# A change to a kernel

A Trainium2 kernel in raw Bass. Each change is traced through the code before it is run; then its result is given, and at the end why.

## The inputs

The reference program's inputs, by name, type and shape:

~~~text
x: float32 [1, 256, 512]
ctx_2048: float32 [1, 4096, 512]
L0_xattn_wq: float32 [512, 2048]
L0_xattn_wk: float32 [512, 512]
L0_xattn_wv: float32 [512, 512]
L0_xattn_wo: float32 [2048, 512]
L0_xattn_wk_ctx: float32 [512, 512]
L0_xattn_wv_ctx: float32 [512, 512]
L0_xattn_q_norm_w: float32 [128]
L0_xattn_k_norm_w: float32 [128]
L0_attn_W_in: float32 [2320, 512]
L0_attn_conv_w: float32 [1280, 4]
L0_attn_conv_b: float32 [1280]
L0_attn_dt_bias: float32 [16]
L0_attn_A_log: float32 [16]
L0_attn_D: float32 [16]
L0_attn_norm_weight: float32 [1024]
L0_attn_W_out: float32 [512, 1024]
L0_ffn_gate_w: float32 [512, 32]
L0_ffn_wg: float32 [32, 512, 192]
L0_ffn_wu: float32 [32, 512, 192]
L0_ffn_wd: float32 [32, 192, 512]
L0_ffn_sg: float32 [512, 384]
L0_ffn_su: float32 [512, 384]
L0_ffn_sd: float32 [384, 512]
~~~

## The kernel

This version passes the check below. Parts that the changes do not touch are left out, as marked.

~~~python
import numpy as np
import concourse.bass as bass
from concourse import mybir
F32 = mybir.dt.float32
F32R = mybir.dt.float32r
ALU = mybir.AluOpType
ACT = mybir.ActivationFunctionType
AX = mybir.AxisListType.X
P = 128
L, DM = 256, 512
TT = L // P
KD = DM // P
# ... lines 13 to 16 left out
REP = NH // NKV
TK = TC + L
KTILES = TK // P
NPAIR = KTILES // 2
CH = 512
NCHK = TC // CH + 1
# ... lines 23 to 27 left out
PIECE = 1024
# ... lines 29 to 34 left out
NEXP = 4
EXP_STEP = 1024
# ... lines 37 to 40 left out
DI, NS, MH, MP = 1024, 128, 16, 64
DX = DI + 2 * NS
DCONV = 4
PAD = DCONV - 1
NCT = DX // P
PAIRS = (8, 0, 2, 4, 6)
NE, FE, TOPK, FS = 32, 192, 6, 384
# ... lines 48 to 59 left out
    def take(self, name, shape, dtype=F32, parts=P):
        n = 4 * int(np.prod(shape))
        n = (n + 31) // 32 * 32
        assert self.used + n <= self.size, (name, self.used, n, self.size)
        t = self.nc.alloc_sbuf_tensor_at(name, [parts, *shape], dtype, offset=self.base + self.used)
        self.used += n
        return t
# ... lines 67 to 72 left out
    def wait_ge(self, sem, value):
        if self.seen.get(sem.name, 0) < value:
            self.seen[sem.name] = value
            self.e.wait_ge(sem, value)
class Plan:
# ... lines 78 to 122 left out
    def add(self, h, qt, c, bank=None):
        bank = self.next_bank() if bank is None else bank
# ... lines 125 to 151 left out
def build_program(nc, t):
    from contextlib import ExitStack
    ctx = ExitStack()
    with ctx:
        def sem(name):
            return ctx.enter_context(nc.semaphore(name))
# ... lines 158 to 165 left out
        bank = [ctx.enter_context(nc.psum_tensor(f"bank{i}", [P, 512], F32)) for i in range(8)]
# ... lines 167 to 169 left out
        keep = region["keep"]
        x_sb = keep.take("x_sb", [TT, DM])
        ident = keep.take("ident", [P])
# ... lines 173 to 176 left out
        stats = keep.take("stats", [TT, 6])
        moments = keep.take("moments", [TT, 2])
# ... lines 179 to 187 left out
        gate_w = keep.take("gate_w", [KD, NE])
# ... lines 189 to 235 left out
        w_xb = sp_.take("w_xb", [KD, 2 * NS + MH])
# ... lines 237 to 240 left out
        w_z = w_in.take("w_z", [KD, DI])
        w_xa = w_in.take("w_xa", [KD, DI])
        x_pad = m23.take("x_pad", [NCT, PAD + L])
        xc = m23.take("xc", [NCT, L])
        gate = m23.take("gate", [TT, DI])
        mv = region["s01"].again()
        w_out = mv.take("w_out", [DI // P, DM])
        decays = [mv.take(f"decays{i}", [MH, P]) for i in range(2)]
        mp = region["pt"].again()
        xdt = [mp.take(f"xdt{i}", [MH, MP]) for i in range(2)]
        state = mp.take("state", [DI])
        y = Region(nc, region["q"].base + 24576, 8192).take("y", [TT, DI])
        xD = Region(nc, region["v"].base + 24576, 8192).take("xD", [TT, DI])
        xds = Region(nc, region["k"].base + 5 * 6144, 4096).take("xds", [DI])
        ms = Region(nc, region["v"].base + 32768, 2048)
# ... lines 256 to 261 stand in the diff
        b_nat = keep.take("b_nat", [NS])
        junk = Region(nc, m23.base, 4096).take("junk", [DI])
        yT = Region(nc, m23.base + 4096, 8192).take("yT", [DI // P, L])
        ysum = keep.take("ysum", [TT, 1])
        yrs = keep.take("yrs", [TT, 1])
# ... lines 267 to 270 left out
        e_hl = [reg.take(f"e_hl{i}", [2, 3, 512], F32R) for i, reg in enumerate([hq, hq, hs, hs, fs])]
        over_xc = Region(nc, m23.base + 14464, 10240)
        fn = over_xc.take("fn", [TT, DM])
        fT = over_xc.take("fT", [KD, L])
        over_gate = Region(nc, m23.base + 24704, 8192)
        fT_parts = over_gate.take("fT_parts", [2, KD, L], F32R)
        fT_hl = [fT_parts[:, 0], fT_parts[:, 1]]
        comb = region["s01"].again().take("comb", [NE, L])
# ... lines 279 to 285 left out
        scores_x = fs.take("scores_x", [TT, NE + 2])
        replaced = fs.take("replaced", [TT, NE + 2])
        top = fs.take("top", [TT, 8])
        cw = fs.take("cw", [TT, NE])
        csum = fs.take("csum", [TT, 1])
        crec = fs.take("crec", [TT, 1])
        cT = fs.take("cT", [L], parts=NE)
        consts = sem("consts")
        ln_stat, ln_rstd, ln_out, ln_turned = sem("ln_stat"), sem("ln_rstd"), sem("ln_out"), sem("ln_turned")
        w_ctx_in = wo_in = [sem(f"in_w_ctx_then_wo{k}") for k in range(KD)]
        first_in = [sem(f"in_first_then_e{s}") for s in range(BT)]
        ctx_in = [sem(f"in_ctx_then_e{i}") for i in range(NCR)]
        x_in, sides_in, w_raw_in = sem("in_x"), sem("in_sides"), sem("in_w_raw")
        k_out, v_out = [sem(f"out_k{i}") for i in range(2)], [sem(f"out_v{i}") for i in range(2)]
        self_out = sem("out_self")
        k_in, v_in = [sem(f"in_k{i}_then_comb") for i in range(NPIECE)], [sem(f"in_v{i}_then_comb") for i in range(NPIECE)]
        small_in, w_xb_in = sem("in_small"), sem("in_w_xb")
        w_xa_in, w_z_in, w_out_in = sem("in_w_xa"), sem("in_w_z"), sem("in_w_out")
        e_in, c_out = ctx_in + first_in, sem("out_c")
        comb_in, comb_total = (k_in + v_in)[:NE // 4], 16 * NKV
        ctx_total = [16 * (NBATCH // NCR)] * NCR + [16] * BT
        out_sent = sem("out_x")
        wc_hi, wc_lo, ctx_hi, ctx_lo, ctx_proj = sem("wc_hi"), sem("wc_lo"), sem("ctx_hi"), sem("ctx_lo"), sem("ctx_proj")
        ksq_done, kssq_done, krs_done, kn_done = sem("ksq"), sem("kssq"), sem("krs"), sem("kn")
        v_hi, v_lo, k_turned, ks_hi, ks_lo, k_tail = sem("v_hi"), sem("v_lo"), sem("k_turned"), sem("ks_hi"), sem("ks_lo"), sem("k_tail")
        w_hi, w_lo, xnT_hi, xnT_lo, rope_done = sem("w_hi"), sem("w_lo"), sem("xnT_hi"), sem("xnT_lo"), sem("rope_done")
        own_proj, own_sq, own_ssq, own_rs, own_nm, own_rot = (sem("own_" + n) for n in ("proj", "sq", "ssq", "rs", "nm", "rot"))
        own_turned, own_hi, own_lo, vself_hi, vself_lo = (sem("own_" + n) for n in ("turned", "hi", "lo", "vhi", "vlo"))
        scored, maxed, nmax, expd, pturned = sem("scored"), sem("maxed"), sem("nmax"), sem("expd"), sem("pturned")
        p_hi, p_lo, pv, inv, spread, rden_done = sem("p_hi"), sem("p_lo"), sem("pv"), sem("inv"), sem("spread"), sem("rden_done")
        ho_sum = sem("ho_sum")
        ho, oT_hi, oT_lo = sem("ho"), sem("oT_hi"), sem("oT_lo")
        wo_hi_done, wo_lo_d, wo_lo_p, wo_done, x1 = sem("wo_hi_done"), sem("wo_lo_dve"), sem("wo_lo_pool"), sem("wo_done"), sem("x1")
        uT_done, ea_done, pads_w_out, zp, gated_z = (sem(n) for n in ("uT_done", "ea_done", "pads_w_out", "zp", "gated_z"))
# ... lines 320 to 325 stand in the diff
        gate_copied, gate_sum, up_copied, up_sum = sem("gate_copied"), sem("gate_sum"), sem("up_copied"), sem("up_sum")
        e_hi, e_lo, upped, silu, weighted, prod, act_hi, act_lo, downed, last_down, o_done = (
            sem(n) for n in ("e_hi", "e_lo", "upped", "silu", "weighted", "prod", "act_hi", "act_lo", "downed", "last_down", "o_done"))
        def own_index(n):
            return n if n < TT else n - TT
# ... lines 331 to 344 left out
                port.wait_ge(rden_done, prev[1] + 1)
        H15 = NH - 1
        BANK_X = {(0, 0): 2, (0, 1): 5, (1, 0): 7, (1, 1): 4}
        BANK_DEC = {(0, 0): (1, 3), (0, 1): (4, 6), (1, 0): (5, 1), (1, 1): (7, 0)}
        BANK_Y = {(0, 0): 3, (0, 1): 6, (1, 0): 6, (1, 1): 7}
        GATE_UP = ((0, 1), (2, 3), (6, 7))
        NUM = {(0, 0): 0, (0, 1): 1, (1, 0): 2, (1, 1): 3}
        v_, ex_, den2_, s_, s2_, ac_, rl_, dt_, dA_ = (d[:, :, :] for d in dtb)
        def pe_program(e):
            pe = Port(e)
            def three(dst, lhs, rhs, first=True, last=True):
                for m, (a, w) in enumerate(PRODUCTS):
                    done = e.matmul(dst, lhs(a), rhs(w), start=first and m == 0, stop=last and m == 2)
                return done
            def turn_rows(n, tt, src):
                b = 6 + tt
                for k in range(KD):
                    done = e.transpose(bank[b][:, k * P:(k + 1) * P], src[:, tt, k * P:(k + 1) * P], ident[:, :])
                done.then_inc(ln_turned, 1)
            def project(i):
# ... lines 365 to 368 left out
                for k in range(KD):
                    for n, (a, w) in enumerate(PRODUCTS):
# ... lines 371 to 407 left out
            for i in range(NT):
# ... lines 409 to 416 left out
                n, half = step_of(i)
# ... lines 418 to 421 left out
            def score(s):
                h, qt, c, b = plan.chunks[s]
                g, lo = h // REP, c * CH
# ... lines 425 to 569 left out
            for tt in range(TT):
                b, span = 6 + tt, slice(tt * P, (tt + 1) * P)
# ... lines 572 to 574 left out
            pe.wait_ge(xpad_done, 4)
            e.transpose(bank[0][:, 0:P], xc[:, 8, 0:P], ident[:, :]).then_inc(gm_bt, 1)
            def x_rows(tt, c, bank_sem, bank_count):
                b, span = BANK_X[tt, c], slice(tt * P, (tt + 1) * P)
                pe.wait_ge(xc_done, 6 + 4 * c)
                pe.wait_ge(bank_sem, bank_count)
                for i in range(4):
                    done = e.transpose(bank[b][:, i * P:(i + 1) * P], xc[:, 4 * c + i, span], ident[:, :])
                done.then_inc(xt, 1)
            def decay_rows(tt, c, q, bank_sem, bank_count):
                b, h0 = BANK_DEC[tt, c][q], 8 * c + 4 * q
                pe.wait_ge(cs_done, 1)
                pe.wait_ge(bank_sem, bank_count)
                for i in range(4):
                    done = e.transpose(bank[b][:, i * P:(i + 1) * P], cs[:, tt, h0 + i:h0 + i + 1].to_broadcast([P, P]), ident[:, :])
                done.then_inc(drow, 1)
            def y_rows(tt, c, bank_sem, bank_count):
                b = BANK_Y[tt, c]
                pe.wait_ge(dmask, NUM[tt, c] + 1)
                pe.wait_ge(xr, 2 * NUM[tt, c] + 1)
                pe.wait_ge(bank_sem, bank_count)
                for i in range(8):
                    h = 8 * c + i
# ... lines 598 to 606 stand in the diff
            x_rows(1, 0, gq, 2)
# ... lines 608 to 614 stand in the diff
            decay_rows(1, 0, 1, dsub_d, 1)
            y_rows(0, 0, dsub_a, 1)
            x_rows(1, 1, dsub_d, 2)
# ... lines 618 to 629 stand in the diff
                pe.wait_ge(bank_sem, bank_count)
# ... lines 631 to 680 stand in the diff
                                 start=k == 0, stop=False)
                        done = e.matmul(bank[b][:, 0:L], w[:, 1, m, k * P:(k + 1) * P], fT_parts[:, 0, k, :], start=False, stop=k == KD - 1)
                    done.then_inc(upped, 1)
            def down(j):
# ... lines 685 to 691 stand in the diff
                    if j == NFT - 1:
                        done.then_inc(last_down, 1)
# ... lines 694 to 707 stand in the diff
            for j in range(NFT - DOWN_LAG, NFT):
                down(j)
# ... lines 710 to 718 stand in the diff
                e.tensor_scalar(write_to[:, tt, :], x_sb[:, tt, :], moments[:, tt, 0:1], rstd[:, tt, :], ALU.subtract, ALU.mult).then_inc(ln_out, 1)
            def rest_of_k(i):
                slot, s, tb = (i // BT) % 2, i % BT, 4 + i % 2
                dve.wait_ge(ks_hi, i + 1)
                hi_at, lo_at = (k_stage[slot][:, :, j, s * P:(s + 1) * P] for j in range(2))
                e.scalar_tensor_tensor(out=lo_at, in0=bank[tb][:, :].rearrange("p (g t) -> p g t", g=NKV), scalar=k_w[:, 0:1], in1=hi_at,
                                       op0=ALU.mult, op1=ALU.subtract).then_inc(ks_lo, 1)
            def after(i):
# ... lines 727 to 730 left out
                e.tensor_scalar(k_ssq[z][:, :], k_ssq[z][:, :], 1.0 / HD, 1e-6, ALU.mult, ALU.add).then_inc(kssq_done, 1)
                dve.wait_ge(v_hi, i + 1)
                e.tensor_tensor(v_stage[slot][:, :, 1, s, :], bank[2 + z][:, :].rearrange("p (g d) -> p g d", g=NKV), v_stage[slot][:, :, 0, s, :],
                                ALU.subtract).then_inc(v_lo, 1)
                dve.wait_ge(krs_done, i + 1)
                e.tensor_tensor(heads(k_normed[z][:, :]), heads(bank[z][:, :]), per_head(k_rs[z][:, :]), ALU.mult).then_inc(kn_done, 1)
            def split_w(c):
                if c < NW:
                    z = c % 2
                    dve.wait_ge(w_hi, c + 1)
                    e.tensor_tensor(w_hl[z][:, 1], w_raw[:, :, :], w_hl[z][:, 0], ALU.subtract).then_inc(w_lo, 1)
            def own_split(n):
# ... lines 743 to 746 left out
                src = bank[7][:, :].rearrange("p (h t) -> p h t", h=4)
                hi, lo = (k_self[0][:, :, to], k_self[1][:, :, to]) if c == 0 else (qT[j][:, 4 * (c - 2):4 * (c - 1), to] for j in range(2))
# ... lines 749 to 775 left out
            for i in range(NT):
# ... lines 777 to 790 left out
                n, half = step_of(i)
# ... lines 792 to 797 left out
            def evict(s):
                h, qt, c, b = plan.chunks[s]
                row, lo = 2 * (h % 2) + qt, c * CH
# ... lines 801 to 817 left out
            def maximum(h, qt):
                row, m = 2 * (h % 2) + qt, 2 * h + qt
# ... lines 820 to 879 left out
            bias = dt_bias[:, :].unsqueeze(1).to_broadcast([P, TT, MH])
# ... lines 881 to 886 left out
            def softplus_steps():
# ... lines 888 to 901 left out
                yield e.scalar_tensor_tensor(out=ac_, in0=ac_, scalar=1.0, in1=s_, op0=ALU.add, op1=ALU.mult).then_inc(dtc, 1)
                yield e.tensor_scalar(rl_, v_, 0.0, None, ALU.max).then_inc(dtc, 1)
                dve.wait_ge(dtc, 16)
                yield e.scalar_tensor_tensor(out=dt_, in0=ac_, scalar=2.0, in1=rl_, op0=ALU.mult, op1=ALU.add).then_inc(dtc, 1)
                dve.wait_ge(dtc, 17)
                dve.wait_ge(ea_done, 1)
                yield e.scalar_tensor_tensor(out=dA_, in0=dt_, scalar=-1.0, in1=ea2, op0=ALU.mult, op1=ALU.mult).then_inc(dtc, 1)
            softplus = softplus_steps()
            for n, lo in enumerate(PAIRS):
                dve.wait_ge(xpad_done, n + 1)
                dve.wait_ge(pads_w_out, 1)
                for j in range(DCONV):
                    for i in range(2):
                        ct, z = lo + i, 2 * (n % 2) + i
                        if j == 0:
                            if n >= 2:
                                dve.wait_ge(xc_done, 2 * (n - 2) + i + 1)
                            e.tensor_scalar(conv_acc[z][:, :], x_pad[:, ct, 0:L], conv_w[:, ct, 0:1], None, ALU.mult).then_inc(conv, 1)
                        else:
                            dve.wait_ge(conv, 8 * n + 2 * (j - 1) + i + 1)
                            e.scalar_tensor_tensor(out=conv_acc[z][:, :], in0=x_pad[:, ct, j:j + L], scalar=conv_w[:, ct, j:j + 1], in1=conv_acc[z][:, :],
# ... lines 923 to 932 stand in the diff
            def x_rows(tt, c):
                b, hh, cc = BANK_X[tt, c], slice(8 * c, 8 * c + 8), slice(c * 512, (c + 1) * 512)
                src = bank[b][:, :].rearrange("p (h d) -> p h d", h=8)
                dve.wait_ge(xt, NUM[tt, c] + 1)
                dve.wait_ge(dtc, 17)
                e.tensor_tensor(xdt[tt][:, hh, :], src, dtb[7][:, tt, hh].unsqueeze(2).to_broadcast([P, 8, MP]), ALU.mult).then_inc(xr, 1)
                dve.wait_ge(xp, 5)
                e.tensor_tensor(xD[:, tt, cc].rearrange("p (h d) -> p h d", h=8), src, d_all[:, hh].unsqueeze(2).to_broadcast([P, 8, MP]),
                                ALU.mult).then_inc(xr, 1)
            def decay_rows(tt, c):
# ... lines 943 to 951 stand in the diff
                dve.wait_ge(gq, tt + 1)
                e.tensor_tensor(decays[tt][:, hh, :], decays[tt][:, hh, :], g_m[tt][:, :].unsqueeze(1).to_broadcast([P, 8, P]), ALU.mult).then_inc(dmask, 1)
            def y_rows(tt, c):
                b, cc, n = BANK_Y[tt, c], slice(c * 512, (c + 1) * 512), NUM[tt, c]
                dve.wait_ge(ydiag, n + 1)
                if tt:
                    dve.wait_ge(xD1, c + 1)
                else:
                    dve.wait_ge(xr, 2 * n + 2)
                e.tensor_tensor(y[:, tt, cc], bank[b][:, :], xD[:, tt, cc], ALU.add).then_inc(yrow, 1)
# ... lines 962 to 990 stand in the diff
            decay_rows(1, 0)
            mask_rows(0, 1)
            y_rows(0, 0)
# ... lines 994 to 1014 stand in the diff
                e.tensor_tensor(dst[:, 1], src[:, :, :], dst[:, 0], ALU.subtract).then_inc(e_lo, 1)
# ... lines 1016 to 1023 stand in the diff
            rest_of_e(0)
# ... lines 1025 to 1033 stand in the diff
                e.max(top[:, tt, :], scores_x[:, tt, :]).then_inc(topk, 1)
            for tt in range(TT):
                dve.wait_ge(topk, 1 + tt)
                e.tensor_copy(top[:, tt, TOPK:8], scores_x[:, tt, NE:NE + 2]).then_inc(topk, 1)
            for tt in range(TT):
                dve.wait_ge(topk, 3 + tt)
                e.match_replace(replaced[:, tt, :], top[:, tt, :], scores_x[:, tt, :], -4.0).then_inc(topk, 1)
            for tt in range(TT):
                dve.wait_ge(topk, 5 + tt)
                e.tensor_scalar(replaced[:, tt, 0:NE], replaced[:, tt, 0:NE], -3.0, None, ALU.is_lt).then_inc(topk, 1)
            for tt in range(TT):
                dve.wait_ge(topk, 7 + tt)
                e.tensor_tensor(cw[:, tt, :], replaced[:, tt, 0:NE], scores_x[:, tt, 0:NE], ALU.mult).then_inc(topk, 1)
            for tt in range(TT):
                dve.wait_ge(topk, 9 + tt)
                e.reduce_sum(csum[:, tt, :], cw[:, tt, :], AX).then_inc(topk, 1)
            for tt in range(TT):
                dve.wait_ge(topk, 11 + tt)
                e.tensor_scalar(csum[:, tt, :], csum[:, tt, :], 1e-20, None, ALU.add).then_inc(topk, 1)
            for tt in range(TT):
                dve.wait_ge(topk, 13 + tt)
                e.reciprocal(crec[:, tt, :], csum[:, tt, :]).then_inc(topk, 1)
# ... lines 1056 to 1058 left out
            def sum_gate(j):
# ... lines 1060 to 1063 left out
                e.tensor_tensor(hid[z][0][:, :], gate_2[z][:, :], bank[GATE_UP[j % 3][0]][:, 0:L], ALU.add).then_inc(gate_sum, 1)
            def sum_up(j):
# ... lines 1066 to 1069 left out
                e.tensor_tensor(up_w[z][:, :], up_2[z][:, :], bank[GATE_UP[j % 3][1]][:, 0:L], ALU.add).then_inc(up_sum, 1)
            def gate_up(j):
# ... lines 1072 to 1075 left out
                    dve.wait_ge(silu, j + 1)
                dve.wait_ge(up_sum, j + 1)
                if j >= 2:
                    dve.wait_ge(act_lo, j - 1)
                e.tensor_tensor(hid[z][1][:, :], hid[z][0][:, :], up_w[z][:, :], ALU.mult).then_inc(prod, 1)
# ... lines 1081 to 1087 stand in the diff
                    rest_of_act(j - 1)
                sum_up(j)
# ... lines 1090 to 1096 stand in the diff
            for tt in range(TT):
                dve.wait_ge(last_down, tt + 1)
                e.tensor_tensor(fn[:, tt, :], x_sb[:, tt, :], bank[4 + tt][:, :], ALU.add).then_inc(o_done, 1)
        def act_program(e):
            act = Port(e)
            def split_ctx(i):
# ... lines 1103 to 1109 left out
                e.copy(ctx_hl[z][:, 0], ctx_raw[b % NCR][:, s]).then_inc(ctx_hi, 1)
            def main_of_k(i):
# ... lines 1112 to 1117 left out
                e.activation(k_stage[slot][:, :, 0, s * P:(s + 1) * P], bank[tb][:, :].rearrange("p (g t) -> p g t", g=NKV), ACT.Copy,
                             scale=k_w[:, 0:1]).then_inc(ks_hi, 1)
# ... lines 1120 to 1162 left out
            for i in range(NT):
# ... lines 1164 to 1174 left out
                n, half = step_of(i)
# ... lines 1176 to 1186 left out
            def exponential(p):
                h, qt, i = plan.parts[p]
                row, z = 2 * (h % 2) + qt, h % 2
                lo, hi = i * EXP_STEP, (i + 1) * EXP_STEP if i < NEXP - 1 else (NCHK - 1) * CH + keys_of(qt, NCHK - 1)
# ... lines 1191 to 1205 left out
            for h in range(NH):
                z = h % 2
                for kk in range(NPAIR):
# ... lines 1209 to 1219 left out
                    e.copy(ring[:, 0, :], bank[tb][:, :]).then_inc(p_hi, 1)
# ... lines 1221 to 1224 left out
                    if kk == SPREAD_AT:
                        act.wait_ge(spread, h + 1)
                        e.copy(rden_all[z][:, :], bank[plan.spread_bank[h]][:, 0:L]).then_inc(rden_done, 1)
# ... lines 1228 to 1233 left out
            e.activation(ea[:, :], a_log[:, :], ACT.Exp).then_inc(ea_done, 1)
            for tt in range(TT):
                act.wait_ge(ln_turned, 3 + tt)
                e.copy(uT[:, :, tt * P:(tt + 1) * P], bank[6 + tt][:, :].rearrange("p (k t) -> p k t", k=KD)).then_inc(uT_done, 1)
            act.wait_ge(dtc, 2)
            e.activation(ex_, ac_, ACT.Exp, scale=-1.0).then_inc(dt_exp, 1)
            def gate_z(tt, c):
                act.wait_ge(zp, 2 * tt + c + 1)
# ... lines 1242 to 1250 stand in the diff
            gate_z(1, 0)
# ... lines 1252 to 1265 stand in the diff
                    done = e.activation(decays[tt][:, h0 + i, :], bank[b][:, i * P:(i + 1) * P], ACT.Relu, bias=cs[:, tt, h0 + i:h0 + i + 1], scale=-1.0)
                done.then_inc(dsub_a, 1)
                rows = decays[tt][:, h0:h0 + 4, :]
                act.wait_ge(dsub_a, d + 1)
                e.activation(rows, rows, ACT.Exp, scale=-1.0).then_inc(dec_e, 1)
            def scale_of_y(tt):
                act.wait_ge(yrow, 4 * tt + 4)
                act.wait_ge(zp, 4)
                act.wait_ge(xp, 5)
                e.activation(junk[:, :], y[:, tt, :], ACT.Square, accum_out=ysum[:, tt, :]).then_inc(ysq_done, 1)
            decay_rows(0, 0)
            decay_rows(0, 1)
            for c in range(2):
                act.wait_ge(st_yo, c + 1)
                e.copy(state[:, c * 512:(c + 1) * 512], bank[(0, 2)[c]][:, :]).then_inc(bnat_st, 1)
            decay_rows(1, 0)
            decay_rows(1, 1)
            scale_of_y(0)
            scale_of_y(1)
            def main_of_e(j):
                act.wait_ge(e_in[j % NRAW], ctx_total[j % NRAW] + 16 * (j // NRAW + 1))
                if j >= NHL:
                    act.wait_ge(downed, j - NHL + 1)
                e.copy(e_hl[j % NHL][:, 0], e_raw[j % NRAW][:, :, :]).then_inc(e_hi, 1)
            def tokens_turned(tt):
# ... lines 1291 to 1304 stand in the diff
                    act.wait_ge(gate_sum, j - 1)
                e.copy(gate_2[j % 2][:, :], bank[GATE_UP[j % 3][0]][:, L:2 * L]).then_inc(gate_copied, 1)
            def copy_up(j):
                act.wait_ge(upped, 2 * j + 2)
                if j >= 2:
                    act.wait_ge(up_sum, j - 1)
                e.copy(up_2[j % 2][:, :], bank[GATE_UP[j % 3][1]][:, L:2 * L]).then_inc(up_copied, 1)
# ... lines 1312 to 1314 left out
            def main_of_act(j):
# ... lines 1316 to 1318 left out
                e.copy(act_hl[j % 3][0][:, :], hid[j % 2][1][:, :]).then_inc(act_hi, 1)
# ... lines 1320 to 1328 left out
        def pool_program(e):
# ... lines 1330 to 1358 left out
            for i in range(NT):
# ... lines 1360 to 1369 left out
                n, half = step_of(i)
# ... lines 1371 to 1374 left out
            def finish_head(h):
                pool.wait_ge(oT_hi, h + 1)
                e.tensor_tensor(outT[1][:, h, :], head_out[h % 2][:, :], outT[0][:, h, :], ALU.subtract).then_inc(oT_lo, 1)
            def rest_of_wo(i):
                if i % 2:
                    pool.wait_ge(wo_hi_done, i + 1)
                    e.tensor_tensor(wo_lo[:, i, :], wo_sb[:, i, :], wo_hi[:, i, :], ALU.subtract).then_inc(wo_lo_p, 1)
# ... lines 1382 to 1390 left out
            for tt in range(TT):
                inverse_std(2 + tt, tt)
            e.memset(x_pad[:, :, 0:PAD], 0.0).then_inc(pads_w_out, 1)
            pool.wait_ge(w_out_in, 16)
            pool.wait_ge(small_in, 112)
# ... lines 1396 to 1410 stand in the diff
                ex0, ex1 = expert_parts(j)
                half = hid[j % 2][0]
                pool.wait_ge(silu, j + 1)
                pool.wait_ge(comb_in[ex0 // 4], comb_total + 16)
                pool.wait_ge(comb_in[ex1 // 4], comb_total + 16)
                if ex0 == ex1:
                    done = e.tensor_tensor(half[:, :], half[:, :], comb[:, ex0, :], ALU.mult)
                else:
                    for p0, ex in ((0, ex0), (H2, ex1)):
                        done = e.tensor_tensor(half[p0:p0 + H2, :], half[p0:p0 + H2, :], comb[p0:p0 + H2, ex, :], ALU.mult)
                done.then_inc(weighted, 1)
        def sp_program(e):
# ... lines 1423 to 1449 left out
            def load_k(g, i, lo=None, hi=None):
                lo, hi = lo or i * PIECE, hi or min((i + 1) * PIECE, TK)
                e.dma_start(kT[:, :, lo:hi].bitcast(F32), k_spill[g][:, :, lo:hi].rearrange("l p t -> p l t")).then_inc(k_in[i], 16)
            def load_v(g, i):
                lo, hi = i * PIECE // P, min((i + 1) * PIECE, TK) // P
# ... lines 1455 to 1475 left out
            for i in range(NT):
# ... lines 1477 to 1482 left out
                n, half = step_of(i)
# ... lines 1484 to 1500 left out
            for h in range(NH):
                for kk in range(NPAIR):
# ... lines 1503 to 1511 left out
                    if n >= 0:
                        h0, k0 = divmod(n, NPAIR)
# ... lines 1514 to 1592 left out
    a["w_out"] = tiles(i["L0_attn_W_out"].T)
# ... lines 1594 to 1597 left out
    a["gate_w"] = tiles(i["L0_ffn_gate_w"])
# ... lines 1599 to 1623 left out
~~~

## The check

Each version is built for the chip and then run in the instruction-level simulator with its race detector on. The run must end, and the outputs must be finite and agree with the reference within bounds. A version can fail by a data race, a semaphore race, a deadlock, NaN or inf, wrong values, a read of memory that it has not written, or a refusal by the build. The simulator fills memory that was never written with NaN and refuses most reads of bytes that still belong to an earlier tile.

## Change 1, to the kernel above

~~~diff
--- before.py
+++ after.py
@@ -256,6 +256,7 @@
         conv_acc = [(ms if i < 2 else mv).take(f"conv_acc{i}", [L]) for i in range(4)]
         dtb = [keep.take(f"dt{i}", [TT, MH]) for i in range(9)]
         cs = keep.take("cs", [TT, MH])
+        ncs = keep.take("ncs", [TT, MH])
         ecs = keep.take("ecs", [MH])
         dec0 = keep.take("dec0", [MH])
         g_m = [keep.take(f"g_m{i}", [P]) for i in range(2)]
@@ -320,6 +321,7 @@
         dt_mm, dtc, dt_exp, xp, xpad_done, conv, xc_done = (sem(n) for n in ("dt_mm", "dtc", "dt_exp", "xp", "xpad_done", "conv", "xc_done"))
         cs_done, gm_bt, gq, bnat_st, xt, xr = (sem(n) for n in ("cs_done", "gm_bt", "gq", "bnat_st", "xt", "xr"))
         dec_exp, drow, dsub_d, dsub_a, dec_e, dmask = (sem(n) for n in ("dec_exp", "drow", "dsub_dve", "dsub_act", "dec_e", "dmask"))
+        xds_state = sem("xds_state")
         xds_off, st_yo, ydiag, yrow, xD1 = (sem(n) for n in ("xds_off", "st_yo", "ydiag", "yrow", "xD1"))
         y_turned, yT_done, ysq_done, ys2, yrs_done, yp, x2 = (sem(n) for n in ("y_turned", "yT_done", "ysq_done", "ys2", "yrs_done", "yp", "x2"))
         fT_h, fT_l, rl_ct, sg_done, sent, topk = (sem(n) for n in ("fT_h", "fT_l", "rl_ct", "sg_done", "sent", "topk"))
@@ -598,9 +600,9 @@
                     done = e.matmul(bank[b][:, i * MP:(i + 1) * MP], decays[tt][:, h, :], xdt[tt][:, h, :], start=True, stop=True)
                 done.then_inc(ydiag, 1)
             x_rows(0, 0, xpad_done, 3)
+            decay_rows(0, 0, 0, xpad_done, 5)
             project_z(1, 1)
-            x_rows(0, 1, cs_done, 2)
-            decay_rows(0, 0, 0, xpad_done, 5)
+            x_rows(0, 1, cs_done, 3)
             decay_rows(0, 0, 1, gated_z, 3)
             decay_rows(0, 1, 0, gated_z, 4)
             decay_rows(0, 1, 1, gq, 1)
@@ -608,7 +610,7 @@
             for c in range(2):
                 b = (0, 2)[c]
                 pe.wait_ge(bnat_st, 1)
-                pe.wait_ge(xds_off, c + 1)
+                pe.wait_ge(xds_state, c + 1)
                 pe.wait_ge(xr, 2)
                 e.matmul(bank[b][:, :], b_nat[:, :], xds[:, c * 512:(c + 1) * 512], start=True, stop=True).then_inc(st_yo, 1)
             decay_rows(1, 0, 0, xr, 4)
@@ -618,12 +620,6 @@
             y_rows(0, 1, dsub_a, 2)
             decay_rows(1, 1, 0, xr, 6)
             decay_rows(1, 1, 1, bnat_st, 2)
-            for c in range(2):
-                b = (2, 5)[c]
-                pe.wait_ge(bnat_st, 3)
-                if c:
-                    pe.wait_ge(dsub_d, 3)
-                e.matmul(bank[b][:, :], xc[:, 9, P:2 * P], state[:, c * 512:(c + 1) * 512], start=True, stop=True).then_inc(st_yo, 1)
             def turn_y(tt, c, bank_sem, bank_count):
                 b = ((1, 3), (0, 2))[tt][c]
                 pe.wait_ge(yrow, 2 * NUM[tt, c] + 2)
@@ -631,50 +627,69 @@
                 for i in range(4):
                     done = e.transpose(bank[b][:, i * P:(i + 1) * P], y[:, tt, (4 * c + i) * P:(4 * c + i + 1) * P], ident[:, :])
                 done.then_inc(y_turned, 1)
-            def project_y(tt, half):
-                b = 4 + tt
+            turn_y(0, 0, dsub_a, 3)
+            for c in range(2):
+                b = (2, 5)[c]
+                pe.wait_ge(bnat_st, 3)
+                if c:
+                    pe.wait_ge(dsub_d, 3)
+                e.matmul(bank[b][:, :], xc[:, 9, P:2 * P], state[:, c * 512:(c + 1) * 512], start=True, stop=True).then_inc(st_yo, 1)
+            def project_y(tt, half, turn_between=None):
                 pe.wait_ge(yT_done, 2 * tt + half + 1)
-                for k in range(4 * half, 4 * half + 4):
-                    done = e.matmul(bank[b][:, :], yT[:, k, tt * P:(tt + 1) * P], w_out[:, k, :], start=k == 0, stop=k == DI // P - 1)
-                if half:
-                    done.then_inc(yp, 1)
+                if tt:
+                    pe.wait_ge(yT_done, 2)
+                for b, lo, n in ((4, 0, 512),) if tt == 0 else ((5, 0, 256), (3, 256, 256)):
+                    for k in range(4 * half, 4 * half + 4):
+                        if turn_between and k == 4 * half + 2:
+                            turn_between()
+                        done = e.matmul(bank[b][:, 0:n], yT[:, k, tt * P:(tt + 1) * P], w_out[:, k, lo:lo + n], start=k == 0, stop=k == DI // P - 1)
+                    if half:
+                        done.then_inc(yp, 1)
             def route_logits(tt):
-                pe.wait_ge(fT_l, 2 * tt + 2)
+                pe.wait_ge(fT_l, 3 * tt + 3)
                 pe.wait_ge(small_in, 112)
-                pe.wait_ge(yT_done, 2)
+                pe.wait_ge(x2, 1)
                 for k in range(KD):
-                    done = e.matmul(bank[3][:, tt * NE:(tt + 1) * NE], fT[:, k, tt * P:(tt + 1) * P], gate_w[:, k, :], start=k == 0, stop=k == KD - 1)
+                    done = e.matmul(bank[4][:, tt * NE:(tt + 1) * NE], fT[:, k, tt * P:(tt + 1) * P], gate_w[:, k, :], start=k == 0, stop=k == KD - 1)
                 done.then_inc(rl_ct, 1)
-            turn_y(0, 0, dsub_a, 3)
             turn_y(0, 1, yrow, 1)
             pe.wait_ge(pads_w_out, 9)
             pe.wait_ge(xr, 8)
             project_y(0, 0)
             y_rows(1, 0, yrow, 4)
             y_rows(1, 1, dsub_d, 4)
-            project_y(0, 1)
-            turn_y(1, 0, dsub_a, 4)
-            turn_y(1, 1, xds_off, 3)
-            pe.wait_ge(xds_off, 4)
+            project_y(0, 1, turn_between=lambda: turn_y(1, 0, dsub_a, 4))
+            turn_y(1, 1, xds_off, 1)
+            pe.wait_ge(xds_off, 2)
             project_y(1, 0)
             pe.wait_ge(ln_out, 5)
             pe.wait_ge(yrow, 6)
             turn_rows(4, 0, fn)
             project_y(1, 1)
             route_logits(0)
+            def up_half(tt):
+                w, span = e_hl[0], slice(tt * P, (tt + 1) * P)
+                pe.wait_ge(e_lo, 1)
+                pe.wait_ge(yT_done, 4)
+                for k0 in (0, 2):
+                    pe.wait_ge(fT_l, 3 * tt + 1 + k0 // 2)
+                    for m, b in enumerate(GATE_UP[0]):
+                        for k in (k0, k0 + 1):
+                            e.matmul(bank[b][:, :].rearrange("p (x t) -> p x t", x=2)[:, :, span], w[:, 0, m, k * P:(k + 1) * P],
+                                     fT_parts[:, :, k, span], start=k == 0, stop=False)
+                            done = e.matmul(bank[b][:, span], w[:, 1, m, k * P:(k + 1) * P], fT_parts[:, 0, k, span], start=False, stop=k == KD - 1)
+                        if tt and k0:
+                            done.then_inc(upped, 1)
+            up_half(0)
             pe.wait_ge(ln_out, 6)
             pe.wait_ge(yrow, 8)
             turn_rows(5, 1, fn)
+            up_half(1)
             def up(j):
                 w = e_hl[j % NHL]
                 pe.wait_ge(e_lo, j + 1)
-                pe.wait_ge(fT_l, 3)
                 if j >= 3:
                     pe.wait_ge(prod, j - 2)
-                else:
-                    pe.wait_ge(yT_done, 4)
-                    if j == 1:
-                        pe.wait_ge(sg_done, 1)
                 for m, b in enumerate(GATE_UP[j % 3]):
                     for k in range(KD):
                         e.matmul(bank[b][:, :].rearrange("p (x t) -> p x t", x=2), w[:, 0, m, k * P:(k + 1) * P], fT_parts[:, :, k, :],
@@ -685,7 +700,7 @@
                 w = e_hl[j % NHL]
                 pe.wait_ge(act_lo, j + 1)
                 if j == 0:
-                    pe.wait_ge(x2, 2)
+                    pe.wait_ge(x2, 3)
                     pe.wait_ge(topk, 19)
                 for tt in range(TT):
                     done = three(bank[4 + tt][:, :], lambda a: act_hl[j % 3][a][:, tt * P:(tt + 1) * P], lambda d: w[:, d, 2, :], j == 0, j == NFT - 1)
@@ -694,14 +709,15 @@
                 if j < NFT - 1:
                     done.then_inc(downed, 1)
             for j in range(NFT):
-                up(j)
-                if j == 0:
+                if j:
+                    up(j)
+                else:
                     route_logits(1)
                 if j == 1:
                     pe.wait_ge(topk, 18)
-                    pe.wait_ge(x2, 2)
+                    pe.wait_ge(x2, 3)
                     for tt in range(TT):
-                        done = e.transpose(bank[4][0:NE, tt * P:(tt + 1) * P], cw[:, tt, :], ident[:, :])
+                        done = e.transpose(bank[5][0:NE, tt * P:(tt + 1) * P], cw[:, tt, :], ident[:, :])
                     done.then_inc(rl_ct, 1)
                 if j >= DOWN_LAG:
                     down(j - DOWN_LAG)
@@ -710,9 +726,10 @@
         def dve_program(e):
             dve = Port(e)
             def layernorm(n, tt, write_to):
-                e.bn_stats(stats[:, tt, :], x_sb[:, tt, :]).then_inc(ln_stat, 1)
+                if n < 5:
+                    e.bn_stats(stats[:, tt, :], x_sb[:, tt, :]).then_inc(ln_stat, 1)
                 dve.wait_ge(ln_stat, 3 * n + 1)
-                e.bn_aggr(moments[:, tt, :], stats[:, tt, :]).then_inc(ln_stat, 1)
+                e.bn_aggr(moments[:, tt, :], stats[:, tt, :] if n < 5 else stats[:, :, :]).then_inc(ln_stat, 1)
                 dve.wait_ge(ln_stat, 3 * n + 2)
                 e.tensor_scalar(shifted[:, tt, :], moments[:, tt, 1:2], 1e-5, None, ALU.add).then_inc(ln_stat, 1)
                 dve.wait_ge(ln_rstd, n + 1)
@@ -923,10 +940,12 @@
                                                    op0=ALU.mult, op1=ALU.add).then_inc(conv, 1)
                     for _ in range((1, 1, 2, 0, 0)[n]):
                         next(softplus)
-            dve.wait_ge(dt_mm, 2)
-            e.tensor_copy(cs[:, :, :].rearrange("p t h -> p (t h)"), bank[5][:, 0:TT * MH]).then_inc(cs_done, 1)
-            dve.wait_ge(cs_done, 1)
-            e.tensor_tensor(dec0[:, :], bank[5][:, 64:64 + MH], cs[:, 0, :], ALU.subtract).then_inc(cs_done, 1)
+                    if n == len(PAIRS) - 1 and j == 1:
+                        dve.wait_ge(dt_mm, 2)
+                        e.tensor_copy(cs[:, :, :].rearrange("p t h -> p (t h)"), bank[5][:, 0:TT * MH]).then_inc(cs_done, 1)
+                        e.tensor_scalar(ncs[:, :, :].rearrange("p t h -> p (t h)"), bank[5][:, 0:TT * MH], -1.0, None, ALU.mult).then_inc(cs_done, 1)
+                        dve.wait_ge(cs_done, 1)
+                        e.tensor_tensor(dec0[:, :], bank[5][:, 64:64 + MH], cs[:, 0, :], ALU.subtract).then_inc(cs_done, 1)
             for tt in range(TT):
                 dve.wait_ge(gm_bt, tt + 1)
                 e.tensor_tensor(g_m[tt][:, :], bank[6 + tt][:, 0:P], upto[:, :], ALU.mult).then_inc(gq, 1)
@@ -943,9 +962,8 @@
                 b, h0 = BANK_DEC[tt, c][0], 8 * c
                 dve.wait_ge(drow, 2 * NUM[tt, c] + 1)
                 dve.wait_ge(cs_done, 1)
-                for i in range(4):
-                    done = e.tensor_scalar(decays[tt][:, h0 + i, :], bank[b][:, i * P:(i + 1) * P], cs[:, tt, h0 + i:h0 + i + 1], 0.0, ALU.subtract, ALU.min)
-                done.then_inc(dsub_d, 1)
+                e.tensor_tensor(decays[tt][:, h0:h0 + 4, :], bank[b][:, :].rearrange("p (h l) -> p h l", h=4),
+                                cs[:, tt, h0:h0 + 4].unsqueeze(2).to_broadcast([P, 4, P]), ALU.min).then_inc(dsub_d, 1)
             def mask_rows(tt, c):
                 hh = slice(8 * c, 8 * c + 8)
                 dve.wait_ge(dec_e, 2 * NUM[tt, c] + 2)
@@ -962,29 +980,34 @@
                 dve.wait_ge(yrow, 2 * n + 1)
                 dve.wait_ge(gated_z, 2 * tt + 2)
                 e.tensor_tensor(y[:, tt, cc], y[:, tt, cc], gate[:, tt, cc], ALU.mult).then_inc(yrow, 1)
-            def turn_y(tt):
-                for c in range(2):
-                    b = ((1, 3), (0, 2))[tt][c]
-                    dve.wait_ge(y_turned, 2 * tt + c + 1)
-                    dve.wait_ge(xc_done, 10)
-                    e.tensor_copy(yT[:, 4 * c:4 * c + 4, tt * P:(tt + 1) * P], bank[b][:, :].rearrange("p (k t) -> p k t", k=4)).then_inc(yT_done, 1)
+            def turn_y(tt, c):
+                b = ((1, 3), (0, 2))[tt][c]
+                dve.wait_ge(y_turned, 2 * tt + c + 1)
+                dve.wait_ge(xc_done, 10)
+                e.tensor_copy(yT[:, 4 * c:4 * c + 4, tt * P:(tt + 1) * P], bank[b][:, :].rearrange("p (k t) -> p k t", k=4)).then_inc(yT_done, 1)
             def scale_of_y(tt):
                 dve.wait_ge(ysq_done, tt + 1)
                 e.tensor_scalar(ysum[:, tt, :], ysum[:, tt, :], 1.0 / DI, 1e-5, ALU.mult, ALU.add).then_inc(ys2, 1)
             def second_sum(tt):
-                dve.wait_ge(yp, tt + 1)
-                dve.wait_ge(yrs_done, tt + 1)
-                e.scalar_tensor_tensor(out=x_sb[:, tt, :], in0=bank[4 + tt][:, :], scalar=yrs[:, tt, :], in1=x_sb[:, tt, :],
-                                       op0=ALU.mult, op1=ALU.add).then_inc(x2, 1)
+                if tt == 0:
+                    dve.wait_ge(yp, 1)
+                    dve.wait_ge(yrs_done, 1)
+                    e.scalar_tensor_tensor(out=x_sb[:, 0, :], in0=bank[4][:, :], scalar=yrs[:, 0, :], in1=x_sb[:, 0, :],
+                                           op0=ALU.mult, op1=ALU.add).then_inc(x2, 1)
+                    return
+                dve.wait_ge(yrs_done, 2)
+                dve.wait_ge(ln_stat, 15)
+                for i in range(2):
+                    cols = slice(256 * i, 256 * i + 256)
+                    dve.wait_ge(yp, 2 + i)
+                    e.scalar_tensor_tensor(out=x_sb[:, 1, cols], in0=bank[(5, 3)[i]][:, 0:256], scalar=yrs[:, 1, :], in1=x_sb[:, 1, cols],
+                                           op0=ALU.mult, op1=ALU.add).then_inc(x2, 1)
+                    dve.wait_ge(x2, 2 + i)
+                    done = e.bn_stats(stats[:, i, :], x_sb[:, 1, cols])
+                done.then_inc(ln_stat, 1)
             x_rows(0, 0)
             x_rows(0, 1)
             decay_rows(0, 0)
-            for c in range(2):
-                hh = slice(8 * c, 8 * c + 8)
-                dve.wait_ge(xr, 2 * c + 1)
-                dve.wait_ge(dec_exp, 1)
-                e.tensor_tensor(xds[:, c * 512:(c + 1) * 512].rearrange("p (h d) -> p h d", h=8), xdt[0][:, hh, :],
-                                dec0[:, hh].unsqueeze(2).to_broadcast([P, 8, MP]), ALU.mult).then_inc(xds_off, 1)
             decay_rows(0, 1)
             mask_rows(0, 0)
             x_rows(1, 0)
@@ -994,21 +1017,23 @@
             x_rows(1, 1)
             y_rows(0, 1)
             decay_rows(1, 1)
+            turn_y(0, 0)
             for c in range(2):
                 b, cc, hh = (2, 5)[c], slice(c * 512, (c + 1) * 512), slice(8 * c, 8 * c + 8)
                 dve.wait_ge(st_yo, c + 3)
+                dve.wait_ge(xds_state, 2)
                 dve.wait_ge(dec_exp, 2)
                 e.tensor_tensor(xds[:, cc].rearrange("p (h d) -> p h d", h=8), bank[b][:, :].rearrange("p (h d) -> p h d", h=8),
                                 ecs[:, hh].unsqueeze(2).to_broadcast([P, 8, MP]), ALU.mult).then_inc(xds_off, 1)
-            turn_y(0)
+            turn_y(0, 1)
             mask_rows(1, 0)
             mask_rows(1, 1)
             scale_of_y(0)
             y_rows(1, 0)
             y_rows(1, 1)
+            turn_y(1, 0)
+            scale_of_y(1)
             second_sum(0)
-            turn_y(1)
-            scale_of_y(1)
             def rest_of_e(j):
                 src, dst = e_raw[j % NRAW], e_hl[j % NHL]
                 dve.wait_ge(e_hi, j + 1)
@@ -1016,8 +1041,10 @@
             def tokens_turned(tt):
                 src = bank[6 + tt][:, :].rearrange("p (k t) -> p k t", k=KD)
                 sl = slice(tt * P, (tt + 1) * P)
-                dve.wait_ge(fT_h, tt + 1)
-                e.tensor_tensor(fT_hl[1][:, :, sl], src, fT_hl[0][:, :, sl], ALU.subtract).then_inc(fT_l, 1)
+                for i in range(2):
+                    k = slice(2 * i, 2 * i + 2)
+                    dve.wait_ge(fT_h, 2 * tt + i + 1)
+                    e.tensor_tensor(fT_hl[1][:, k, sl], src[:, k], fT_hl[0][:, k, sl], ALU.subtract).then_inc(fT_l, 1)
                 e.tensor_copy(fT[:, :, sl], src).then_inc(fT_l, 1)
             dve.wait_ge(x2, 1)
             layernorm(4, 0, fn)
@@ -1025,9 +1052,9 @@
             rest_of_e(1)
             tokens_turned(0)
             second_sum(1)
-            dve.wait_ge(x2, 2)
             layernorm(5, 1, fn)
             tokens_turned(1)
+            rest_of_e(2)
             dve.wait_ge(sg_done, 1)
             dve.wait_ge(sent, 2)
             for tt in range(TT):
@@ -1081,7 +1108,6 @@
             def rest_of_act(j):
                 dve.wait_ge(act_hi, j + 1)
                 e.tensor_tensor(act_hl[j % 3][1][:, :], hid[j % 2][1][:, :], act_hl[j % 3][0][:, :], ALU.subtract).then_inc(act_lo, 1)
-            rest_of_e(2)
             for j in range(NFT):
                 sum_gate(j)
                 if j:
@@ -1090,7 +1116,7 @@
                 gate_up(j)
                 if j == 0:
                     dve.wait_ge(rl_ct, 3)
-                    e.tensor_copy(cT[:, :], bank[4][0:NE, 0:L]).then_inc(topk, 1)
+                    e.tensor_copy(cT[:, :], bank[5][0:NE, 0:L]).then_inc(topk, 1)
                 if 1 <= j and j + 2 < NFT:
                     rest_of_e(j + 2)
             rest_of_act(NFT - 1)
@@ -1242,9 +1268,13 @@
                 e.activation(gate[:, tt, c * 512:(c + 1) * 512], bank[(3, 4)[c]][:, :], ACT.Silu).then_inc(gated_z, 1)
             gate_z(0, 0)
             gate_z(0, 1)
+            def pad_x(n):
+                act.wait_ge(xp, n + 1)
+                e.copy(x_pad[:, PAIRS[n]:PAIRS[n] + 2, PAD:], bank[n % 3][:, :].rearrange("p (c t) -> p c t", c=2)).then_inc(xpad_done, 1)
+            pad_x(0)
             for n, lo in enumerate(PAIRS):
-                act.wait_ge(xp, n + 1)
-                e.copy(x_pad[:, lo:lo + 2, PAD:], bank[n % 3][:, :].rearrange("p (c t) -> p c t", c=2)).then_inc(xpad_done, 1)
+                if n + 1 < len(PAIRS):
+                    pad_x(n + 1)
                 for i in range(2):
                     act.wait_ge(conv, 8 * n + 7 + i)
                     e.activation(xc[:, lo + i, :], conv_acc[2 * (n % 2) + i][:, :], ACT.Silu, bias=conv_b[:, lo + i:lo + i + 1]).then_inc(xc_done, 1)
@@ -1252,14 +1282,16 @@
             act.wait_ge(gm_bt, 3)
             e.copy(b_nat[:, :], bank[0][:, 0:P]).then_inc(bnat_st, 1)
             gate_z(1, 1)
-            act.wait_ge(cs_done, 2)
+            act.wait_ge(cs_done, 3)
             e.activation(dec0[:, :], dec0[:, :], ACT.Exp).then_inc(dec_exp, 1)
             e.activation(ecs[:, :], cs[:, 1, :], ACT.Exp).then_inc(dec_exp, 1)
             def decay_rows(tt, c):
                 d = NUM[tt, c]
                 act.wait_ge(dsub_d, d + 1)
-                rows = decays[tt][:, 8 * c:8 * c + 4, :]
-                e.activation(rows, rows, ACT.Exp, scale=1.0).then_inc(dec_e, 1)
+                for i in range(4):
+                    row = decays[tt][:, 8 * c + i, :]
+                    done = e.activation(row, row, ACT.Exp, bias=ncs[:, tt, 8 * c + i:8 * c + i + 1], scale=1.0)
+                done.then_inc(dec_e, 1)
                 h0, b = 8 * c + 4, BANK_DEC[tt, c][1]
                 act.wait_ge(drow, 2 * d + 2)
                 for i in range(4):
@@ -1291,14 +1323,19 @@
                 sl = slice(tt * P, (tt + 1) * P)
                 act.wait_ge(ln_turned, 5 + tt)
                 act.wait_ge(yrow, 8)
-                e.copy(fT_hl[0][:, :, sl], bank[6 + tt][:, :].rearrange("p (k t) -> p k t", k=KD)).then_inc(fT_h, 1)
+                for i in range(2):
+                    k = slice(2 * i, 2 * i + 2)
+                    e.copy(fT_hl[0][:, k, sl], bank[6 + tt][:, 2 * i * P:(2 * i + 2) * P].rearrange("p (k t) -> p k t", k=2)).then_inc(fT_h, 1)
             main_of_e(0)
+            act.wait_ge(y_turned, 4)
+            act.wait_ge(yT_done, 3)
+            e.copy(yT[:, 4:8, P:2 * P], bank[2][:, :].rearrange("p (k t) -> p k t", k=4)).then_inc(yT_done, 1)
             main_of_e(1)
             tokens_turned(0)
+            main_of_e(2)
             tokens_turned(1)
             act.wait_ge(rl_ct, 2)
-            e.activation(scores_x[:, :, 0:NE], bank[3][:, 0:TT * NE].rearrange("p (t e) -> p t e", t=TT), ACT.Sigmoid).then_inc(sg_done, 1)
-            main_of_e(2)
+            e.activation(scores_x[:, :, 0:NE], bank[4][:, 0:TT * NE].rearrange("p (t e) -> p t e", t=TT), ACT.Sigmoid).then_inc(sg_done, 1)
             def copy_gate(j):
                 act.wait_ge(upped, 2 * j + 1)
                 if j >= 2:
@@ -1396,15 +1433,21 @@
             for k in range(DI // P):
                 e.tensor_tensor(w_out[:, k, :], w_out[:, k, :], nw[:, k:k + 1].to_broadcast([P, DM]), ALU.mult).then_inc(pads_w_out, 1)
             for c in range(2):
+                hh = slice(8 * c, 8 * c + 8)
+                pool.wait_ge(xr, 2 * c + 1)
+                pool.wait_ge(dec_exp, 1)
+                e.tensor_tensor(xds[:, c * 512:(c + 1) * 512].rearrange("p (h d) -> p h d", h=8), xdt[0][:, hh, :],
+                                dec0[:, hh].unsqueeze(2).to_broadcast([P, 8, MP]), ALU.mult).then_inc(xds_state, 1)
+            for c in range(2):
                 cc = slice(c * 512, (c + 1) * 512)
-                pool.wait_ge(xds_off, c + 3)
+                pool.wait_ge(xds_off, c + 1)
                 e.tensor_tensor(xD[:, 1, cc], xD[:, 1, cc], xds[:, cc], ALU.add).then_inc(xD1, 1)
             for tt in range(TT):
                 pool.wait_ge(ys2, tt + 1)
                 e.tensor_tensor(yrs[:, tt, :], ysum[:, tt, :], power[:, 0:1], ALU.pow).then_inc(yrs_done, 1)
             inverse_std(4, 0)
             inverse_std(5, 1)
-            pool.wait_ge(yp, 2)
+            pool.wait_ge(yp, 3)
             for i in range(2):
                 e.memset(scores_x[:, :, NE + i:NE + i + 1], -1.0 - i).then_inc(sent, 1)
             for j in range(NFS, NFT):
~~~

### Trace

1. Hunks in order, no judgement.
- Memory: `ncs` (128 bytes) joins `keep`.
- Semaphores: `xds_state` is new.
- PE, scan: `decay_rows(0,0,0)` goes before `project_z(1,1)`; `x_rows(0,1)` waits `cs_done` 3; state matmuls wait `xds_state`.
- PE, tail: `turn_y(0,0)` goes before the state-output matmuls; `project_y(1)` splits over banks 5 and 3; logits move to bank 4; `up_half` replaces `up(0)`; `cw` turns into bank 5.
- DVE: `layernorm(5)` takes two-part stats; `cs`, `ncs`, `dec0` move into the conv loop; decays use `min`; `turn_y` is per chunk; `second_sum(1)` is in two parts; `fT_l` counts 3 per tt.
- ACT: `pad_x` runs one pair ahead; Exp takes bias `ncs`; ACT copies yT (1,1); `main_of_e(2)` is earlier; sigmoid reads bank 4.
- Pool: builds the first `xds`; waits `yp` 3.

2. `cs_done`: the copy gives 1, `ncs` 2, `dec0` 3, all from the DVE queue. PE `x_rows(0,1, cs_done, 3)` overwrites bank 5, whose three readers are exactly these. ACT waits 3 before using `ncs` and `dec0`, and PE `decay_rows` reads only `cs`, at 1. Can DVE at n=4, j=1 block on `dt_mm` 2 for ever? Softplus steps run 4+4+8 over n=0,1,2, so the inputs precede n=4. The PE instruction giving `dt_mm` 2 is left out, but printed `x_rows(0,0)` needs only `xc_done` 6, and no printed line ahead of the cs use needs n=4 finished. No cycle is shown.

3. `pad_x`: at n=0 ACT waits `xp` 2, then conv 7 and 8; at n=3 it waits `xp` 5, then conv 31; at n=4 no pad remains. DVE n=4 needs `xpad_done` 5 and `xc_done` 5, 6, which come at ACT n=3 and n=2. Pairs land in disjoint rows of `x_pad`. The PE projection order is left out, so whether a `gm` matmul sits between them is not printed. PE's `pe.wait_ge(xpad_done, 4)` and later lines agree with the new order.

4. Decay arithmetic: the bank holds cs_l along the row. `min(cs_l, cs_p)` followed by Exp with bias -cs_p gives exp(min(cs_l-cs_p, 0)), as before. Shapes are [P,4,P] on both inputs, one in PSUM and one in SBUF, which is legal. Each Exp row takes a [P,1] bias; only the fourth increments `dec_e`, and ScalarE is strict FIFO.

5. `xds`: Pool waits `xr` 1 then 3 (after each `xdt[0]` half) and `dec_exp` 1; every operand is in SBUF, so its PSUM ban is not touched. PE waits `xds_state` c+1. DVE overwrites `xds` after `st_yo` 3 and `xds_state` 2; `st_yo` 3 follows both state matmuls on PE, which the Trainium skill's TensorE page says complete in program order. Pool's `xD1` now waits `xds_off` 1, 2, and the old first two increments are gone. PE `turn_y(1,1, xds_off, 1)` and wait 2 match bank 2 and bank 5 readers. Counts close.

6. Early `turn_y(0,0)`: bank 1 was last read by ACT at `dsub_a` 3, which is awaited, and `yrow` 2 comes earlier on DVE. DVE reaches its copy after `decay_rows(1,1)`, whose rows PE issued first. No circle. `turn_y(1,0)` sits at k=6 of `project_y(0,1)`: it writes bank 0 (free at `dsub_a` 4) while the group is open in bank 4. A `start` clears bits only in its own bank, so the partial sum survives. It needs `yrow` 6, which needs `ydiag` 3, already issued. `y_turned` order stays (0,0),(0,1),(1,0),(1,1).

7. yT (1,1) on ACT: it waits `y_turned` 4 and `yT_done` 3, then increments to 4, so the counter has one order across engines. PE turned it into bank 2 before needing 4. The bytes overlap x_pad, whose readers precede `y_turned` 4.

8. `project_y(1)`: bank 5 is free by `xds_off` 2; bank 3 held `turn_y(0,1)`, read by `yT_done` 2, and that wait is present. `yp` runs 1, 2, 3. DVE waits 2 for bank 5 and 3 for bank 3; Pool waits 3. The `x2` order is 1, then 2, 3.

9. Stats: `layernorm(4)` ends at `ln_stat` 15. `second_sum(1)` waits 15, writes `stats[:,0]` and `stats[:,1]`, and only the second increments, to 16. `layernorm(5)` waits 3·5+1 = 16. VectorE is FIFO, so the first write is finished too. Each record covers 256 columns, so equal weights aggregate correctly, and `stats[:, :, :]` is contiguous [2,6].

10. Does bank 4 hold `project_y(0)` when the logits land? `route_logits(0)` waits `x2` 1, its reader. The second logits group starts at column 32 and clears bits, not data, of the finished first. It waits `fT_l` 6. `down(0)` waits `topk` 19, and DVE passed `sg_done` before topk, so sigmoid's read is done.

11. `up_half`: tt=0 waits `fT_l` 1 then 2; tt=1 waits 4 then 5. For k0=0, banks 0 and 1 take k=0,1; for k0=2, k=2,3. tt=1's start in bank 0 clears bits when tt=0's columns are already summed, and it writes columns 128:256 and 384:512 only. `upped` gets 1 for bank 0 and 2 for bank 1, both at tt=1. Bank 0 and bank 1 readers are covered by `yT_done` 4.

12. Removed waits in `up(j)`: j=1 uses banks 2 and 3. Bank 2's ACT read is before `yT_done` 4. Bank 3's read by `second_sum(1)` has no named wait there; `pe.wait_ge(ln_out, 6)` comes after `x2` 3 on DVE and precedes it on PE. j=2 uses banks 6, 7, closed by `fT_l` 6 in `route_logits(1)`. `cw` turning into bank 5 waits `x2` 3, and `cT` reads bank 5 on rl_ct 3.

13. `main_of_e(2)` no longer follows `rl_ct` 2. Which live bytes could `e_hl[2]` in `hs` hit? The definition of `hs` is left out. `w_out` lies in the first 16 KiB of `s01`, which `comb` (32 KiB) also covers while `e_hl` slots cycle, so `hs` should not overlap it. `ln_turned` 5 has already put the xdt, state and y readers behind. DVE `rest_of_e(2)` waits `e_hi` 3, given before `tokens_turned(1)`: no deadlock.

14. Weighing: no printed line fails. Unseen remainders are the free room in `keep` for 128 bytes, the PE projection order under `pad_x`, and the site of `hs`. The riskiest new access is `up(1)` into bank 3 after the split `second_sum(1)`, closed by `pe.wait_ge(ln_out, 6)`. The forecast is a pass.

Verdict before the run: it passes the check (chance of passing: 81 in 100).

### Result

The version failed with a data race.

~~~text
PsumBankConflict: PSUM bank conflict (core 0): DVE READ(bank6) and the earlier Activation READ(bank6) both use PSUM bank 6, partitions 0-31, and nothing orders them: the earlier instruction is Activation instruction #682 and engine DVE is only synchronized with Activation instructions through #681.
Prior Instruction I-11457 : ACT TensorCopy out=[dt.float32r@fT_parts_202_set+512:[[2048, 128], [256, 2], [1, 128]]] in=[dt.float32@bank6_set+256:[[512, 128], [1, 256]]]  update:S[fT_h]++1
Current Instruction I-9230 : DVE TensorTensor wait:S[fT_h]>=1 out=[dt.float32r@fT_parts_202_set+1024:[[2048, 128], [256, 2], [1, 128]]] in=[dt.float32@bank6_set:[[512, 128], [1, 256]], dt.float32r@fT_parts_202_set:[[2048, 128], [256, 2], [1, 128]]] op=AluOpType.subtract  update:S[fT_l]++1
~~~

## Trying a fix

The message names two reads of bank 6. The earlier is Activation instruction #682, I-11457: the second copy in ACT `tokens_turned(0)`, columns 256 to 511, whose increment makes `fT_h` 2. The current one is DVE I-9230, the first subtraction, columns 0 to 255, waiting for `fT_h` 1. Count 1 comes from the first copy, so DVE is synchronized only through #681, and both engines may use the bank at once. Disjoint columns do not help: the Trainium skill's PSUM page says that two engines reading one bank and quadrant collide. The change set this off with `dve.wait_ge(fT_h, 2 * tt + i + 1)`. DVE has to wait for both copies: 2 for `tt` 0, 4 for `tt` 1. The same line mends bank 7, where 3 was too low, and keeps the half-wise `fT_l` counts.

~~~diff
--- before.py
+++ after.py
@@ -1044,5 +1044,5 @@
                 for i in range(2):
                     k = slice(2 * i, 2 * i + 2)
-                    dve.wait_ge(fT_h, 2 * tt + i + 1)
+                    dve.wait_ge(fT_h, 2 * tt + 2)
                     e.tensor_tensor(fT_hl[1][:, k, sl], src[:, k], fT_hl[0][:, k, sl], ALU.subtract).then_inc(fT_l, 1)
                 e.tensor_copy(fT[:, :, sl], src).then_inc(fT_l, 1)
~~~

Both ACT copies of a token block now finish before DVE first reads its bank, for bank 6 at count 2 and bank 7 at 4. ACT makes the two copies with no wait between them, so no new cycle arises, and every `fT_l` count stays. A second fault may have been hidden: `e_hl[2]` is written earlier and the site of `hs` is left out, and the split `second_sum(1)` and `up_half` come later. A pass is likelier than not. Chance of passing: 77 in 100.

The patched version passed the check.

The pass confirms that holding DVE's first subtraction until both ACT copies are done removes the conflict in bank 6 and leaves no later fault that the check sees; the patched version was not run on a chip. It cures the fault. It gives up the overlap of that subtraction with ACT's second copy, so the two `fT_h` increments per block now act as one. The split of `fT_l` stays. Bank 7 was mended by the same line; no run tested it alone.

## Why change 1 failed

The rule, from the message and the Trainium skill's PSUM page, is that two engines need ordering per bank and quadrant, reads included. Before the change a single ACT copy read the whole block and met DVE's wait only when finished. A chip meets the fault when the reads overlap in time: the page measured such ScalarE and VectorE reads as raising `PSUM_COLLISION`, and says that colliding readers mostly get wrong data.

The trace in hindsight. No step opened the body of `tokens_turned`; step 13 names it only for its place in the order. Step 1 reduces it to "`fT_l` counts 3 per tt", and step 11 checks only PE's side: "tt=0 waits `fT_l` 1 then 2; tt=1 waits 4 then 5". It took the producer's handshake as sound without asking which bank ACT's next instruction reads, though both loops are printed.

Step 14's "no printed line fails" is therefore false, since the printed wait for `fT_h` fails, and the step ranked the wrong access as riskiest; the bank 3 access of step 12 is ordered by `pe.wait_ge(ln_out, 6)`. Step 13's inference about `hs` is sound as far as it goes: `comb` and `w_out` are each the first tile taken after `region["s01"].again()`, so both should start at its base (the body of `again` is left out), `comb` is the larger, and `comb` is live while the `e_hl` slots cycle in a kernel that passes, so `hs` should avoid both. The patched version keeps the early `main_of_e(2)` and passes. The other counts rechecked here hold: `cs_done` 3, `ln_stat` 16, and logits waits 3 and 6.

To carry over. When one engine's access to a PSUM bank, a read or a write, is split into pieces so that a second engine can start after the first piece, check by bank and quadrant, not by column, that the remaining pieces are ordered with the second engine's accesses, even where both only read.
